# Two attention stages with spiking feed-forward networks over 4096 tokens

A Trainium2 kernel in raw Bass, and a series of changes to it. Each change is traced through the code, then its result is given.

A prelude handles the 4096 tokens in eight groups of 512. The sync queue loads `px` and stores results, the vector engine normalises into `pxn` and splits `pqk` into three bf16 parts, gpsimd computes `prstd`, the tensor engine transposes and projects, and the scalar engine copies PSUM results to SBUF. Two phases then walk 32 tiles of 128 tokens through `iterations`, with score chunks rotating over three 1024-column PSUM buffers and with `bank_f` and `bank_g` taking the smaller products. Each engine runs its own instruction stream, and hand-written semaphore counts order every access across engines. `need` leaves out a wait only when its count is a Python integer of zero or less.

## The inputs

The reference program's inputs, by name, type and shape:

~~~text
L0_attn_a_x: float32 [2, 2048, 256]
L0_attn_a_w_in: float32 [768, 256]
L0_attn_a_b_in: float32 [768]
L0_attn_a_w_out: float32 [256, 256]
L0_attn_a_b_out: float32 [256]
L0_attn_b_Wq: float32 [256, 256]
L0_attn_b_bq: float32 [256]
L0_attn_b_Wk: float32 [256, 256]
L0_attn_b_bk: float32 [256]
L0_attn_b_Wv: float32 [256, 256]
L0_attn_b_bv: float32 [256]
L0_attn_b_temperature: float32 [16, 1, 1]
L0_ffn_W_fc: float32 [1024, 256]
L0_ffn_W_proj: float32 [256, 1024]
~~~

## The kernel

This version passes the check below. Parts that the changes do not touch are left out, as marked.

~~~python
from contextlib import ExitStack
import concourse.bass as bass
from concourse import mybir
FP32 = mybir.dt.float32
BF16 = mybir.dt.bfloat16
ALU = mybir.AluOpType
ACT = mybir.ActivationFunctionType
AX = mybir.AxisListType
P = 128
BATCH, SEQ, D = 2, 2048, 256
H, DH = 16, 16
FF = 1024
KC = D // P
TOK = BATCH * SEQ
T = TOK // P
TPB = SEQ // P
GROUP = 512
NG = TOK // GROUP
SUB = GROUP // P
BANK = 512
CH = 1024
NCH = SEQ // CH
CPT = H * NCH
NBUF = 3
HALF = H // 2
EPS = 1e-5
BETA, THRESHOLD, STEPS = 0.9, 1.0, 5
PARTS = 3
Q_SLOTS = [0, 0, 0, 1, 1, 1, 2, 2]
K_SLOTS = [0, 1, 2, 0, 1, 2, 0, 1]
DRAIN = 3
LIF_OPS = 1 + 5 * (STEPS - 1)
N_PRELUDE_LOADS, N_WEIGHT_LOADS = 3, 10
PROD_AT = [8, 9, 11, 12, 13, 14, 16, 17], [22, 23, 25, 26, 27, 28, 30, 31]
def build(nc, x, w_in, b_in_col, b_in_row, w_out, b_out, wq, bq_col, wkv, bkv_row, temp, w_fc, w_proj, out):
    q_parts = nc.dram_tensor("q_parts", (PARTS, D, TOK), BF16).ap()
    k_parts = nc.dram_tensor("k_parts", (PARTS, D, TOK), BF16).ap()
    v_rows = nc.dram_tensor("v_rows", (TOK, D), FP32).ap()
    x2_rows = nc.dram_tensor("x2_rows", (TOK, D), FP32).ap()
    kb_parts = nc.dram_tensor("kb_parts", (PARTS, TOK, D), BF16).ap()
    vb_parts = nc.dram_tensor("vb_parts", (PARTS, TOK, D), BF16).ap()
    qb_cols = nc.dram_tensor("qb_cols", (T * P, D), FP32).ap()
    ctx = ExitStack()
    with ctx:
        def sb(name, shape, dt=FP32):
            return ctx.enter_context(nc.sbuf_tensor(name, shape, dt))
        def pb(name, shape):
            return ctx.enter_context(nc.psum_tensor(name, shape, FP32))
        def sem(name):
            return ctx.enter_context(nc.semaphore(name))
# ... lines 51 to 54 left out
        def carve(n):
            nonlocal at
            at += n
            return big[:, at - n:at]
# ... lines 59 to 131 left out
        px_loaded, p_stats, p_aggr, p_rstd, p_xn = (sem(n) for n in ("px_loaded", "p_stats", "p_aggr", "p_rstd", "p_xn"))
        p_tr, p_xT, p_qk, p_qkf, p_v, p_vs = (sem(n) for n in ("p_tr", "p_xT", "p_qk", "p_qkf", "p_v", "p_vs"))
        p_split, p_stored = sem("p_split"), sem("p_stored")
        keys_loaded = [sem(f"keys_loaded{b}") for b in range(BATCH)]
        q_loaded = [sem(f"q_loaded{r}") for r in range(2)]
# ... lines 137 to 157 left out
        def need(eng, s, value):
            if not (isinstance(value, int) and value <= 0):
                eng.wait_ge(s, value)
        def stand_alone(eng, *waits):
            waits = [(s, n if isinstance(n, int) else eng.to_reg(n)) for s, n in waits]
            eng.wait_ge(consts, 4)
            for s, n in waits:
                need(eng, s, n)
        def tile_at(it, lag):
            if isinstance(it, int) and not 0 <= it - lag < T:
                return None
            return it - lag
        def iterations(eng, body, cuts=(T,)):
            for it in range(4):
                body(it, it % 2, 0)
            low = 4
            for n, cut in enumerate(cuts):
                with eng.Fori(low, cut, 2) as it:
                    body(it, 0, n)
                    body(it + 1, 1, n)
                low = cut
            for it in range(low, T + DRAIN):
                body(it, it % 2, len(cuts) - 1)
        def chunk_buffer(par, c):
            q, pair = CPT * par + c, 2 * CPT
            if q >= NBUF:
                return q % NBUF, NBUF
            return q, pair + q - max(n for n in range(pair) if n % NBUF == q)
        @block.sync
        def _(sp):
# ... lines 188 to 203 left out
            def load_x(g):
                sp.dma_start(px, x[bass.ds(g * GROUP, GROUP), :].rearrange("(s p) d -> p s d", p=P)).then_inc(px_loaded, 16)
            def store_group(g):
                cols = bass.ds(g * GROUP, GROUP)
                stand_alone(sp, (p_vs, g + 1))
                sp.dma_start(v_rows[cols, :].rearrange("(s p) d -> p s d", p=P), pv_sb).then_inc(p_stored, 16)
                stand_alone(sp, (p_split, 4 * g + 4))
                for a in range(PARTS):
                    sp.dma_start(q_parts[a, :, cols].rearrange("(m p) n -> p m n", p=P), pparts[:, a, 0:KC, :]).then_inc(p_stored, 16)
                    sp.dma_start(k_parts[a, :, cols].rearrange("(m p) n -> p m n", p=P), pparts[:, a, KC:2 * KC, :]).then_inc(p_stored, 16)
            load_x(0)
            for n, (dst, src) in enumerate(loads):
                sp.dma_start(dst, src).then_inc(w_in_loaded if n < N_PRELUDE_LOADS else w_loaded, 16)
            with sp.Fori(0, NG - 1) as g:
                stand_alone(sp, (p_xn, g + 1))
                load_x(g + 1)
                store_group(g)
            store_group(NG - 1)
            sp.wait_ge(p_stored, 16 * 7 * NG)
            sp.wait_ge(p_qk, 4 * NG)
            sp.wait_ge(p_v, NG)
            def load_q(i, par):
                for s in range(8):
                    src = q_parts[Q_SLOTS[s], :, bass.ds(i * P, P)].rearrange("(h d) n -> d h n", d=DH)
                    sp.dma_start(qstack[s * DH:(s + 1) * DH, par, :, :], src).then_inc(q_loaded[par], 16)
# ... lines 229 to 260 left out
            def load_b(i, par):
                for s in range(8):
                    for side, (parts, slots) in enumerate(((kb_parts, Q_SLOTS), (vb_parts, K_SLOTS))):
                        src = parts[slots[s], bass.ds(i * P, P), :].rearrange("(r j) d -> r (j d)", r=DH)
                        sp.dma_start(bstack[s * DH:(s + 1) * DH, par, side, :], src).then_inc(b_loaded[par], 16)
                sp.dma_start(qcol[:, par, :], qb_cols[bass.ds(i * P, P), :]).then_inc(b_loaded[par], 16)
# ... lines 267 to 275 left out
                    stand_alone(sp, (x3_ready, i))
                    sp.dma_start(x2_in[:, :], x2_rows[bass.ds(i * P, P), :]).then_inc(x2_loaded, 16)
                    stand_alone(sp, (prod_added, 4 * i + 4))
                    for g in range(4):
                        sp.dma_start(pieces[:, g, :], prod[32 * g:32 * g + DH, :].rearrange("r (j d) -> r j d", j=8)) \
                          .then_inc(pieces_loaded, 16)
                i = tile_at(it, 3)
                if i is not None:
                    r = (par + 1) % 2
                    stand_alone(sp, (ffn_out, T + i + 1))
                    sp.dma_start(out[bass.ds(i * P, P), :], xout[:, r, :]).then_inc(out_stored[r], 16)
            iterations(sp, phase_b, (T - 2,))
            for r in range(2):
                sp.wait_ge(out_stored[r], 16 * T // 2)
        @block.tensor
        def _(pe):
            mm = nc.tensor.matmul
            def transpose2(dst, src):
                for k in range(KC):
                    last = nc.tensor.transpose(dst[:, k * P:(k + 1) * P], src[:, k * P:(k + 1) * P], ident[:, :])
                return last
            pe.wait_ge(w_in_loaded, 16 * N_PRELUDE_LOADS)
            pe.wait_ge(consts, 4)
            def tr(g):
                pe.wait_ge(p_xn, g + 1)
                need(pe, p_xT, g)
                for k in range(KC):
                    for s in range(SUB):
                        last = nc.tensor.transpose(score[0][:, k * GROUP + s * P:k * GROUP + (s + 1) * P],
                                                   pxn[:, s, k * P:(k + 1) * P], ident[:, :])
                last.then_inc(p_tr, 1)
            def project(g):
                pe.wait_ge(p_xT, g + 1)
                need(pe, p_qkf, g)
                for m in range(2 * KC):
                    dst = score[1 + m // 2][:, (m % 2) * GROUP:(m % 2 + 1) * GROUP]
                    for k in range(KC):
                        last = mm(dst, w_in_sb[:, k, m * P:(m + 1) * P], pxT[:, k, :], start=(k == 0), stop=(k == KC - 1))
                    last.then_inc(p_qk, 1)
                need(pe, p_vs, g)
                for s in range(SUB):
                    dst = (bank_f, bank_g)[s // 2][:, (s % 2) * D:(s % 2 + 1) * D]
                    for k in range(KC):
                        mm(dst, pxT[:, k, s * P:(s + 1) * P], w_in_sb[:, k, 2 * D:3 * D], start=(k == 0), stop=False)
                    last = mm(dst, ones[:, :], bv_row, start=False, stop=True)
                last.then_inc(p_v, 1)
            tr(0)
            tr(1)
            project(0)
            with pe.Fori(1, NG - 1) as g:
                tr(g + 1)
                project(g)
            project(NG - 1)
            pe.wait_ge(p_qkf, NG)
            pe.wait_ge(p_vs, NG)
            pe.wait_ge(w_loaded, 16 * N_WEIGHT_LOADS)
            def ffn_transpose(n):
                pe.wait_ge(ffn_xn, n + 1)
                need(pe, ffn_ysb, n)
                transpose2(bank_f, xn).then_inc(ffn_tr, 1)
            def ffn_up(n, f, part):
                if f % 4 == 0:
                    if part == 0:
                        pe.wait_ge(ffn_xT, n + 1)
                    else:
                        pe.wait_ge(ffn_relu, 2 * n + 1)
                for k in range(KC):
                    last = mm(bank_f[:, (f % 4) * P:(f % 4 + 1) * P], w_fc_sb[:, k, f * P:(f + 1) * P], xnT[:, k, :],
                              start=(k == 0), stop=(k == KC - 1))
                if f % 4 == 3:
                    last.then_inc(ffn_fc, 1)
            def ffn_down(n, f):
                if f == 0:
                    pe.wait_ge(ffn_sq, 2 * n + 2)
                last = mm(bank_f[:, 0:D], hid[:, f * P:(f + 1) * P], w_proj_sb[:, f, :], start=(f == 0), stop=(f == FF // P - 1))
                if f == FF // P - 1:
                    last.then_inc(ffn_y, 1)
            def phase_a(it, par, b):
                i, i1, i3 = tile_at(it, 0), tile_at(it, 1), tile_at(it, 3)
                if isinstance(it, int):
                    b = min(it, T - 1) // TPB
                if i is not None:
                    if isinstance(i, int):
                        pe.wait_ge(q_loaded[par], 128 * (i // 2 + 1))
                    else:
                        pe.wait_ge(q_loaded[par], 64 * (i - par) + 128)
                    pe.wait_ge(keys_loaded[b], 128)
                for c in range(CPT):
                    if i is not None:
                        buf, ago = chunk_buffer(par, c)
                        need(pe, exp_a, CPT * i + c - ago + 1)
                        for k in range(CH // BANK):
                            col = (c % NCH) * CH + k * BANK
                            last = mm(score[buf][:, k * BANK:(k + 1) * BANK], qstack[:, par, c // NCH, :],
                                      keys[:, b, c // NCH, col:col + BANK], start=True, stop=True)
                        last.then_inc(scores_a, 1)
                    if i3 is not None:
# ... lines 373 to 452 left out
                        if c in (3, 4, 6, 7):
                            f = 2 * (3, 4, 6, 7).index(c)
                            ffn_up(T + i2, f, f // 4)
                            ffn_up(T + i2, f + 1, f // 4)
                        if 18 <= c < 22:
                            ffn_down(T + i2, 2 * (c - 18))
                            ffn_down(T + i2, 2 * (c - 18) + 1)
                    if i1 is not None and c in PROD_AT[0]:
                        n = PROD_AT[0].index(c)
                        product(i1, 1, n // 2, n % 2)
                    if i is not None and c in PROD_AT[1]:
                        n = PROD_AT[1].index(c)
                        product(i, 0, n // 2, n % 2)
            iterations(pe, phase_b)
        @block.vector
        def _(dve):
            v = nc.vector
            v.memset(ones[:, :], 1.0).then_inc(consts, 1)
            v.memset(power[:, :], -0.5).then_inc(consts, 1)
            v.memset(qw[:, :, :, :], 0.0).then_inc(consts, 1)
            dve.wait_ge(w_in_loaded, 16 * N_PRELUDE_LOADS)
            v.tensor_scalar(bq_scaled[:, :], bin_col[:, 0:KC], DH ** -0.5, None, ALU.mult).then_inc(bq_ready, 1)
            def norm(g):
                dve.wait_ge(px_loaded, 16 * (g + 1))
                for s in range(SUB):
                    v.bn_stats(pstat[:, s, :], px[:, s, :]).then_inc(p_stats, 1)
                need(dve, p_rstd, 2 * g)
                for s in range(SUB):
                    stand_alone(dve, (p_stats, SUB * g + s + 1))
                    v.bn_aggr(pmv[:, s, :], pstat[:, s, :]).then_inc(p_aggr, 1)
                dve.wait_ge(p_rstd, 2 * g + 2)
                need(dve, p_tr, g)
                dve.wait_ge(p_aggr, SUB * g + SUB)
                for s in range(SUB):
                    last = v.tensor_scalar(pxn[:, s, :], px[:, s, :], pmv[:, s, 0:1], prstd[:, s:s + 1], ALU.subtract, ALU.mult)
                last.then_inc(p_xn, 1)
            def split(g):
                dve.wait_ge(p_qkf, g + 1)
                need(dve, p_stored, 16 * 7 * g)
                v.tensor_copy(pparts[:, 0, :, :], pqk).then_inc(p_split, 1)
                dve.wait_ge(p_split, 4 * g + 1)
                v.tensor_tensor(pres, pqk, pparts[:, 0, :, :], ALU.subtract).then_inc(p_split, 1)
                dve.wait_ge(p_split, 4 * g + 2)
                v.tensor_copy(pparts[:, 1, :, :], pres).then_inc(p_split, 1)
                dve.wait_ge(p_split, 4 * g + 3)
                v.tensor_tensor(pparts[:, 2, :, :], pres, pparts[:, 1, :, :], ALU.subtract).then_inc(p_split, 1)
            norm(0)
            norm(1)
            split(0)
            with dve.Fori(1, NG - 1) as g:
                norm(g + 1)
                split(g)
            split(NG - 1)
            def ffn_norm(n, par, done, count):
                dve.wait_ge(done, count)
                v.bn_stats(st[:, 0, :], xin[:, par, :]).then_inc(ffn_stats, 1)
                stand_alone(dve, (ffn_stats, n + 1), (ffn_xn, n))
                v.bn_aggr(mv[:, 0, :], st[:, 0, :]).then_inc(ffn_mv, 1)
            def ffn_result(n, par, stored, count):
                dve.wait_ge(lif, LIF_OPS * (n + 1))
                need(dve, stored, count)
                v.scalar_tensor_tensor(out=xout[:, par, :], in0=cnt[:, :], scalar=1.0 / STEPS, in1=xin[:, par, :],
                                       op0=ALU.mult, op1=ALU.add).then_inc(ffn_out, 1)
            def phase_a(it, par, _):
                i, i1, i2, i3 = (tile_at(it, n) for n in range(4))
                r1, r3 = 1 - par, 1 - par
                for c in range(CPT):
                    if i is not None:
                        if c == 0:
                            need(dve, att_dlt, i - 1)
                        dve.wait_ge(scores_a, CPT * i + c + 1)
                        v.tensor_reduce(nmax[:, par, c // NCH, c % NCH:c % NCH + 1], score[chunk_buffer(par, c)[0]][:, :],
                                        AX.X, ALU.max, negate=True).then_inc(max_a, 1)
                    if i1 is not None:
                        if c == 0:
                            dve.wait_ge(max_a, CPT * i1 + CPT)
                            need(dve, att_dlt, i1)
                            v.tensor_tensor(nrow[:, :], nmax[:, r1, :, 0], nmax[:, r1, :, 1], ALU.min).then_inc(att_min, 1)
                        if c == 4:
                            dve.wait_ge(att_sum, 2 * i1 + 2)
                            v.reciprocal(rec[:, :], tot[:, :]).then_inc(att_rec, 1)
                        if c == 11:
                            dve.wait_ge(oproj, i1 + 1)
                            need(dve, ffn_out, i1 - 1)
                            if isinstance(i1, int):
                                dve.wait_ge(xv_loaded[r1], 32 * (i1 // 2 + 1))
                            else:
                                dve.wait_ge(xv_loaded[r1], 16 * (i1 - r1) + 32)
                            v.tensor_tensor(xin[:, r1, :], bank_g[:, 0:D], xa[:, r1, :], ALU.add).then_inc(ffn_x1, 1)
                        if c == 12:
                            ffn_norm(i1, r1, ffn_x1, i1 + 1)
                    if i3 is not None and c == 5:
                        dve.wait_ge(ffn_out, i3 + 1)
                        v.bn_stats(st[:, 1, :], xout[:, r3, :]).then_inc(qkv_stats, 1)
                        stand_alone(dve, (qkv_stats, i3 + 1), (qkv_xn, i3))
                        v.bn_aggr(mv[:, 1, :], st[:, 1, :]).then_inc(qkv_mv, 1)
                    if i2 is not None and c == 24:
# ... lines 550 to 552 left out
            def row_min(i, par, half):
                t0 = HALF * half
                dve.wait_ge(max_b, CPT * i + CPT // 2 * (half + 1))
                need(dve, w_dlt, 2 * i + half)
                v.tensor_tensor(nrow[:, 0:HALF], nmax[:, par, t0:t0 + HALF, 0], nmax[:, par, t0:t0 + HALF, 1], ALU.min) \
                    .then_inc(w_min, 1)
            def row_rec(i, half):
                dve.wait_ge(w_sum, 2 * (2 * i + half) + 2)
                v.reciprocal(rec[:, 0:HALF], tot[:, 0:HALF]).then_inc(w_rec, 1)
            def phase_b(it, par, _):
                i, i1, i2, i3 = (tile_at(it, n) for n in range(4))
                for c in range(CPT):
                    if i is not None:
                        if c == 0:
                            need(dve, w_dlt, 2 * (i - 1))
                            if isinstance(i, int) and i == 0:
                                dve.wait_ge(att_dlt, T)
                        dve.wait_ge(scores_b, CPT * i + c + 1)
                        v.tensor_reduce(nmax[:, par, c // NCH, c % NCH:c % NCH + 1], score[chunk_buffer(par, c)[0]][:, :],
                                        AX.X, ALU.max, negate=True).then_inc(max_b, 1)
                    if i1 is not None:
                        if c == 0:
                            row_min(i1, 1 - par, 1)
                        if c == 4:
                            row_rec(i1, 1)
                        for sc in range(4):
                            if c == PROD_AT[0][2 * sc + 1] + 1:
                                dve.wait_ge(prod_ready, 8 * i1 + 4 + sc + 1)
                                dve.wait_ge(prod_kept, 4 * i1 + sc + 1)
                                cols = prod[:, sc * BANK:(sc + 1) * BANK]
                                v.tensor_tensor(cols, bank_g[:, :], cols, ALU.add).then_inc(prod_added, 1)
                        if c == CPT - 1:
                            ffn_norm(T + i1, 1 - par, x3_ready, i1 + 1)
                    if i is not None:
                        if c == 16:
                            row_min(i, par, 0)
                        if c == 20:
                            row_rec(i, 0)
                    if i3 is not None and c == 26:
                        if isinstance(i3, int) and i3 < 2:
                            dve.wait_ge(x2_stored[1 - par], 16 * T // 2)
                            dve.wait_ge(qkv_xn, T)
                        ffn_result(T + i3, 1 - par, out_stored[1 - par], 8 * (i3 - (1 - par)))
            iterations(dve, phase_b)
        @block.scalar
        def _(act):
            a = nc.scalar
            act.wait_ge(bq_ready, 1)
            act.wait_ge(w_in_loaded, 16 * N_PRELUDE_LOADS)
            def group(g):
                act.wait_ge(p_tr, g + 1)
                need(act, p_v, g)
                for k in range(KC):
                    last = a.activation(pxT[:, k, :], score[0][:, k * GROUP:(k + 1) * GROUP], ACT.Copy)
                last.then_inc(p_xT, 1)
                need(act, p_split, 4 * g)
                for m in range(2 * KC):
                    act.wait_ge(p_qk, 4 * g + m + 1)
                    src = score[1 + m // 2][:, (m % 2) * GROUP:(m % 2 + 1) * GROUP]
                    if m < KC:
                        last = a.activation(pqk[:, m, :], src, ACT.Identity, bias=bq_scaled[:, m:m + 1], scale=DH ** -0.5)
                    else:
                        last = a.activation(pqk[:, m, :], src, ACT.Identity, bias=bin_col[:, m:m + 1])
                last.then_inc(p_qkf, 1)
                act.wait_ge(p_v, g + 1)
                need(act, p_stored, 16 * 7 * g)
                a.activation(pv_sb[:, 0:2, :], bank_f[:, :].rearrange("p (s d) -> p s d", s=2), ACT.Copy)
                a.activation(pv_sb[:, 2:4, :], bank_g[:, :].rearrange("p (s d) -> p s d", s=2), ACT.Copy).then_inc(p_vs, 1)
            group(0)
            with act.Fori(1, NG) as g:
                group(g)
            def ffn_columns(n):
                act.wait_ge(ffn_tr, n + 1)
                need(act, ffn_fc, 2 * n)
                a.activation(xnT[:, :, :], bank_f[:, 0:D].rearrange("p (k n) -> p k n", k=KC), ACT.Copy).then_inc(ffn_xT, 1)
            def ffn_act(n, part):
                act.wait_ge(ffn_fc, 2 * n + part + 1)
                if part == 0:
                    need(act, ffn_y, n)
                a.activation(hid[:, part * BANK:(part + 1) * BANK], bank_f[:, :], ACT.Relu).then_inc(ffn_relu, 1)
            def ffn_take(n):
                act.wait_ge(ffn_y, n + 1)
                need(act, lif, LIF_OPS * n)
                a.activation(y[:, :], bank_f[:, 0:D], ACT.Copy).then_inc(ffn_ysb, 1)
            act.wait_ge(w_loaded, 16 * N_WEIGHT_LOADS)
            def phase_a(it, par, _):
                i, i1, i3 = tile_at(it, 0), tile_at(it, 1), tile_at(it, 3)
                for c in range(CPT):
                    if i is not None:
                        if c == 0:
                            need(act, att_sum, 2 * (i - 1))
                        act.wait_ge(max_a, CPT * i + c + 1)
                        s = score[chunk_buffer(par, c)[0]]
                        a.activation(s[:, :], s[:, :], ACT.Exp, bias=nmax[:, par, c // NCH, c % NCH:c % NCH + 1],
                                     accum_out=esum[:, par, c // NCH, c % NCH:c % NCH + 1]).then_inc(exp_a, 1)
                    if i1 is not None:
                        if c == 2:
                            act.wait_ge(att_dlt, i1 + 1)
                            need(act, att_sum, 2 * i1)
                            a.activation(fac[:, :, :], dlt[:, :, :], ACT.Exp).then_inc(att_fac, 1)
                        if c == 7:
                            act.wait_ge(opt_tr, i1 + 1)
                            a.activation(optT[:, :, :], bank_g[:, 0:D].rearrange("p (k n) -> p k n", k=KC), ACT.Copy) \
                                .then_inc(opt_T, 1)
                        if c == 16:
                            ffn_columns(i1)
                        if c == 19:
                            ffn_act(i1, 0)
                        if c == 22:
                            ffn_act(i1, 1)
                        if c == 30:
                            ffn_take(i1)
                    if i3 is not None:
                        r = 1 - par
                        if c == 13:
                            act.wait_ge(qkv_tr, i3 + 1)
                            need(act, qkv_q, i3)
                            a.activation(xn2T[:, :, :], bank_g[:, 0:D].rearrange("p (k n) -> p k n", k=KC), ACT.Copy) \
# ... lines 671 to 684 left out
            def row_fac(i, half):
                act.wait_ge(w_dlt, 2 * i + half + 1)
                need(act, w_qw, 2 * i + half)
                a.activation(fac[:, 0:HALF, :], dlt[:, 0:HALF, :], ACT.Exp).then_inc(w_fac, 1)
            def phase_b(it, par, _):
                i, i1, i2 = tile_at(it, 0), tile_at(it, 1), tile_at(it, 2)
                for c in range(CPT):
                    if i is not None:
                        if c == 0:
                            need(act, w_sum, 2 * 2 * (i - 1))
                            if isinstance(i, int) and i == 0:
                                act.wait_ge(att_sum, 2 * T)
                            need(act, prod_ready, 8 * (i - 1) + 4)
                        if c == CPT // 2:
                            need(act, prod_ready, 8 * i)
                        act.wait_ge(max_b, CPT * i + c + 1)
                        a.activation(expo[:, c // NCH, (c % NCH) * CH:(c % NCH + 1) * CH], score[chunk_buffer(par, c)[0]][:, :],
                                     ACT.Exp, bias=nmax[:, par, c // NCH, c % NCH:c % NCH + 1],
                                     accum_out=esum[:, par, c // NCH, c % NCH:c % NCH + 1]).then_inc(exp_b, 1)
                    if i1 is not None and c == 2:
                        row_fac(i1, 1)
                    if i2 is not None:
                        if c == 2:
                            ffn_columns(T + i2)
                        if c == 5:
                            ffn_act(T + i2, 0)
                        if c == 8:
                            ffn_act(T + i2, 1)
                        if c == 27:
                            ffn_take(T + i2)
                    if i is not None:
                        if c == 17:
                            row_fac(i, 0)
                        for sc in range(4):
                            if c == min(PROD_AT[1][2 * sc + 1] + 1, CPT - 1):
                                act.wait_ge(prod_ready, 8 * i + sc + 1)
                                need(act, pieces_loaded, 16 * 4 * i)
                                a.activation(prod[:, sc * BANK:(sc + 1) * BANK], bank_g[:, :], ACT.Copy).then_inc(prod_kept, 1)
            iterations(act, phase_b)
        @block.gpsimd
        def _(pool):
            g_ = nc.gpsimd
            g_.memset(ident[:, :], 0.0).then_inc(ident0, 1)
            pool.wait_ge(ident0, 1)
            g_.affine_select(out=ident[:, :], in_=ident[:, :], compare_op=ALU.not_equal, fill=1.0, base=0,
                             pattern=[[-1, P]], channel_multiplier=1).then_inc(consts, 1)
            pool.wait_ge(consts, 4)
            def group_rstd(g):
                stand_alone(pool, (p_aggr, SUB * g + SUB), (p_xn, g))
                g_.tensor_scalar(pvar, pmv[:, :, 1], EPS, 0.0, ALU.add, ALU.add).then_inc(p_rstd, 1)
                pool.wait_ge(p_rstd, 2 * g + 1)
                g_.tensor_tensor(prstd, pvar, power[:, 0:SUB], ALU.pow).then_inc(p_rstd, 1)
            group_rstd(0)
            with pool.Fori(1, NG) as g:
                group_rstd(g)
            def normalise(n, which, got, step, dst, src, free, count):
                stand_alone(pool, (got, n + 1))
                g_.tensor_scalar(var[:, which:which + 1], mv[:, which, 1:2], EPS, 0.0, ALU.add, ALU.add).then_inc(step, 1)
                pool.wait_ge(step, 2 * n + 1)
                g_.tensor_tensor(rstd[:, which:which + 1], var[:, which:which + 1], power[:, 0:1], ALU.pow).then_inc(step, 1)
                stand_alone(pool, (step, 2 * n + 2), (free, count))
                return g_.tensor_scalar(dst, src, mv[:, which, 0:1], rstd[:, which:which + 1], ALU.subtract, ALU.mult)
            def square(n, part):
                pool.wait_ge(ffn_relu, 2 * n + part + 1)
                h = hid[:, part * BANK:(part + 1) * BANK]
                g_.tensor_tensor(h, h, h, ALU.mult).then_inc(ffn_sq, 1)
            def neuron(n, steps):
                def op(k, ins):
                    ins.then_inc(lif, 1)
                    stand_alone(pool, (lif, LIF_OPS * n + k))
                for step in steps:
                    k = 5 * (step - 2) + 1
                    if step == 1:
                        stand_alone(pool, (ffn_ysb, n + 1), (ffn_out, n))
                        op(1, g_.tensor_scalar(cnt[:, :], y[:, :], THRESHOLD, 0.0, ALU.is_gt, ALU.add))
                        continue
                    last_mem, last_spk = (y, cnt) if step == 2 else (mem, spk)
                    op(k + 1, g_.tensor_scalar(mem[:, :], last_mem[:, :], BETA, 0.0, ALU.mult, ALU.add))
                    op(k + 2, g_.tensor_tensor(mem[:, :], mem[:, :], y[:, :], ALU.add))
                    op(k + 3, g_.tensor_tensor(mem[:, :], mem[:, :], last_spk[:, :], ALU.subtract))
                    op(k + 4, g_.tensor_scalar(spk[:, :], mem[:, :], THRESHOLD, 0.0, ALU.is_gt, ALU.add))
                    op(k + 5, g_.tensor_tensor(cnt[:, :], cnt[:, :], spk[:, :], ALU.add))
            def spread(ap, m):
                return ap.unsqueeze(2).broadcast_to([P, ap.shape[1], m])
            def normalise_rows(i, par):
                pool.wait_ge(att_min, i + 1)
                g_.tensor_tensor(dlt[:, :, :], spread(nrow[:, :], NCH), nmax[:, par, :, :], ALU.subtract).then_inc(att_dlt, 1)
                pool.wait_ge(att_fac, i + 1)
                pool.wait_ge(exp_a, CPT * i + CPT)
                g_.tensor_tensor(sume[:, :, :], esum[:, par, :, :], fac[:, :, :], ALU.mult).then_inc(att_sum, 1)
                pool.wait_ge(att_sum, 2 * i + 1)
                g_.tensor_tensor(tot[:, :], sume[:, :, 0], sume[:, :, 1], ALU.add).then_inc(att_sum, 1)
                pool.wait_ge(att_rec, i + 1)
                g_.tensor_tensor(wgt[:, :, :], sume[:, :, :], spread(rec[:, :], NCH), ALU.mult).then_inc(att_step, 1)
                pool.wait_ge(att_step, 2 * i + 1)
                g_.tensor_tensor(wsum[:, :], wgt[:, :, 0], wgt[:, :, 1], ALU.add).then_inc(att_step, 1)
                pool.wait_ge(att_step, 2 * i + 2)
                if isinstance(i, int):
                    pool.wait_ge(xv_loaded[par], 32 * (i // 2 + 1))
                else:
                    pool.wait_ge(xv_loaded[par], 16 * (i - par) + 32)
                need(pool, opt_tr, i)
                g_.tensor_tensor(opt.rearrange("p (h d) -> p h d", h=H), va[:, par, :].rearrange("p (h d) -> p h d", h=H),
                                 spread(wsum[:, :], DH), ALU.mult).then_inc(att_opt, 1)
            def split_kv(i):
                stand_alone(pool, (qkv_kvf, i + 1), (parts_stored, 16 * 2 * PARTS * i))
                g_.tensor_scalar(kvparts[:, 0, :], kvf, 1.0, 0.0, ALU.mult, ALU.add).then_inc(qkv_split, 1)
                pool.wait_ge(qkv_split, 4 * i + 1)
                g_.tensor_tensor(kvres, kvf, kvparts[:, 0, :], ALU.subtract).then_inc(qkv_split, 1)
                stand_alone(pool, (qkv_split, 4 * i + 2))
                g_.tensor_scalar(kvparts[:, 1, :], kvres, 1.0, 0.0, ALU.mult, ALU.add).then_inc(qkv_split, 1)
                pool.wait_ge(qkv_split, 4 * i + 3)
                g_.tensor_tensor(kvparts[:, 2, :], kvres, kvparts[:, 1, :], ALU.subtract).then_inc(qkv_split, 1)
# ... lines 798 to 837 left out
            def add_pieces(i, par):
                pool.wait_ge(x2_loaded, 16 * (i + 1))
                pool.wait_ge(pieces_loaded, 16 * 4 * (i + 1))
                need(pool, ffn_out, T + i - 1)
                for g in range(4):
                    src = x2_in[:, :] if g == 0 else xin[:, par, :]
                    ins = g_.tensor_tensor(xin[:, par, :], src, pieces[:, g, :], ALU.add)
                    if g < 3:
                        ins.then_inc(x3_step, 1)
                        pool.wait_ge(x3_step, 3 * i + g + 1)
                ins.then_inc(x3_ready, 1)
# ... lines 849 to 866 left out
_NAMES = ["x", "w_in", "b_in_col", "b_in_row", "w_out", "b_out", "wq", "bq_col", "wkv", "bkv_row", "temp", "w_fc", "w_proj"]
def kernel(**inputs):
    import numpy as np
    import concourse.bacc as bacc
    from concourse.bass_utils import run_bass_kernel_spmd as run
    a = {n: np.asarray(v) for n, v in inputs.items()}
    w_in = a["L0_attn_a_w_in"].reshape(H, 3, DH, D).transpose(1, 0, 2, 3).reshape(3 * D, D)
# ... lines 874 to 891 left out
    for name in _NAMES:
        arrays["in_" + name] = np.ascontiguousarray(laid[name])
        args.append(nc.dram_tensor("in_" + name, arrays["in_" + name].shape, FP32, kind="ExternalInput").ap())
    out = nc.dram_tensor("out", (BATCH, SEQ, D), FP32, kind="ExternalOutput").ap()
# ... lines 896 to 899 left out
~~~

## The check

Each version is built for the chip and then run in the instruction-level simulator with its race detector on. The run must end, and the outputs must be finite and agree with the reference within bounds. A version can fail by a data race (a PSUM bank conflict among them), a semaphore race, a deadlock, NaN or inf, wrong values, a read of memory that it has not written, or a refusal by the build. The simulator fills memory that was never written with NaN and refuses most reads of bytes that still belong to an earlier tile.

## Change 1, to the kernel above

~~~diff
--- before.py
+++ after.py
@@ -320,9 +320,7 @@
                     last = mm(dst, ones[:, :], bv_row, start=False, stop=True)
                 last.then_inc(p_v, 1)
             tr(0)
-            tr(1)
-            project(0)
-            with pe.Fori(1, NG - 1) as g:
+            with pe.Fori(0, NG - 1) as g:
                 tr(g + 1)
                 project(g)
             project(NG - 1)
@@ -497,9 +495,7 @@
                 dve.wait_ge(p_split, 4 * g + 3)
                 v.tensor_tensor(pparts[:, 2, :, :], pres, pparts[:, 1, :, :], ALU.subtract).then_inc(p_split, 1)
             norm(0)
-            norm(1)
-            split(0)
-            with dve.Fori(1, NG - 1) as g:
+            with dve.Fori(0, NG - 1) as g:
                 norm(g + 1)
                 split(g)
             split(NG - 1)
@@ -599,13 +595,13 @@
             a = nc.scalar
             act.wait_ge(bq_ready, 1)
             act.wait_ge(w_in_loaded, 16 * N_PRELUDE_LOADS)
-            def group(g):
+            with act.Fori(0, NG) as g:
                 act.wait_ge(p_tr, g + 1)
-                need(act, p_v, g)
+                act.wait_ge(p_v, g)
                 for k in range(KC):
                     last = a.activation(pxT[:, k, :], score[0][:, k * GROUP:(k + 1) * GROUP], ACT.Copy)
                 last.then_inc(p_xT, 1)
-                need(act, p_split, 4 * g)
+                act.wait_ge(p_split, 4 * g)
                 for m in range(2 * KC):
                     act.wait_ge(p_qk, 4 * g + m + 1)
                     src = score[1 + m // 2][:, (m % 2) * GROUP:(m % 2 + 1) * GROUP]
@@ -615,12 +611,9 @@
                         last = a.activation(pqk[:, m, :], src, ACT.Identity, bias=bin_col[:, m:m + 1])
                 last.then_inc(p_qkf, 1)
                 act.wait_ge(p_v, g + 1)
-                need(act, p_stored, 16 * 7 * g)
+                act.wait_ge(p_stored, 16 * 7 * g)
                 a.activation(pv_sb[:, 0:2, :], bank_f[:, :].rearrange("p (s d) -> p s d", s=2), ACT.Copy)
                 a.activation(pv_sb[:, 2:4, :], bank_g[:, :].rearrange("p (s d) -> p s d", s=2), ACT.Copy).then_inc(p_vs, 1)
-            group(0)
-            with act.Fori(1, NG) as g:
-                group(g)
             def ffn_columns(n):
                 act.wait_ge(ffn_tr, n + 1)
                 need(act, ffn_fc, 2 * n)
@@ -729,14 +722,11 @@
             g_.affine_select(out=ident[:, :], in_=ident[:, :], compare_op=ALU.not_equal, fill=1.0, base=0,
                              pattern=[[-1, P]], channel_multiplier=1).then_inc(consts, 1)
             pool.wait_ge(consts, 4)
-            def group_rstd(g):
+            with pool.Fori(0, NG) as g:
                 stand_alone(pool, (p_aggr, SUB * g + SUB), (p_xn, g))
                 g_.tensor_scalar(pvar, pmv[:, :, 1], EPS, 0.0, ALU.add, ALU.add).then_inc(p_rstd, 1)
                 pool.wait_ge(p_rstd, 2 * g + 1)
                 g_.tensor_tensor(prstd, pvar, power[:, 0:SUB], ALU.pow).then_inc(p_rstd, 1)
-            group_rstd(0)
-            with pool.Fori(1, NG) as g:
-                group_rstd(g)
             def normalise(n, which, got, step, dst, src, free, count):
                 stand_alone(pool, (got, n + 1))
                 g_.tensor_scalar(var[:, which:which + 1], mv[:, which, 1:2], EPS, 0.0, ALU.add, ALU.add).then_inc(step, 1)
~~~

The first passes that the tensor, vector, scalar and gpsimd engines ran ahead of their prelude loops become pass 0 of those loops, with the scalar and gpsimd bodies inlined. Two things are to be checked: whether every wait whose count is zero at `g` equal to 0 is legal and passes at once, and whether `tr`, `project`, `norm` and `split` keep their order for every group from 0 to `NG - 1`.

`need` drops a wait only for a Python integer, so a count built from the loop variable is always emitted. At `g` equal to 0 the register counts that hold zero are `p_qkf` and `p_vs` in `project`, `p_stored` in `split`, `p_v`, `p_split` and `p_stored` on the scalar engine, and `p_xn` on gpsimd. The form is not new: the scalar loop already waited on `4 * g + m + 1`. A semaphore standing at 0 satisfies a greater-or-equal test against 0, so all seven pass at once. Each guards a buffer against its previous group, and group 0 has none.

`NG` is 8, so `Fori(0, NG - 1)` runs `g` from 0 to 6. The tensor engine issues `tr(0)`, `tr(1)`, `project(0)`, and so on to `tr(7)`, `project(6)`, `project(7)`. The vector engine issues `norm(0)`, `norm(1)`, `split(0)`, through `norm(7)`, `split(6)`, `split(7)`. The scalar and gpsimd loops cover 0 to 7. Every group appears once and in the former order, so all counts end where their waiters expect them.

Verdict: it passes the check.

Result: the version passed the check.

## Change 2, to the kernel above

~~~diff
--- before.py
+++ after.py
@@ -320,9 +320,7 @@
                     last = mm(dst, ones[:, :], bv_row, start=False, stop=True)
                 last.then_inc(p_v, 1)
             tr(0)
-            tr(1)
-            project(0)
-            with pe.Fori(1, NG - 1) as g:
+            with pe.Fori(0, NG - 1) as g:
                 tr(g + 1)
                 project(g)
             project(NG - 1)
~~~

The tensor engine's separate `tr(1)` and `project(0)` are folded into its prelude loop, which now starts at 0. Two things are to be checked: whether the waits on `p_qkf` and `p_vs` in `project` pass at once when their register count is zero, and whether `tr(g + 1)` still waits on `p_xT` until `score[0]` has been read for group `g`.

`project` calls `need(pe, p_qkf, g)` and `need(pe, p_vs, g)`. With `g` a loop variable both waits are emitted, and on the first pass the register holds 0 while both semaphores stand at 0 or more. They pass at once. Group 0 is the first to fill `score[1]`, `score[2]`, `bank_f` and `bank_g`, so nothing of an earlier group is lost. On pass 1 both counts are 1, which the scalar engine gives after reading group 0 from those banks.

`tr(g + 1)` calls `need(pe, p_xT, g + 1)`, which is 1 on the first pass. The scalar engine raises `p_xT` once per group, on the last copy from `score[0]` into `pxT`, so a count of `g + 1` means group `g` has been read. Its own earlier waits for that group are `p_tr` at `g + 1` and `p_v` at `g`. These come from `tr(g)` and `project(g - 1)`, both issued ahead of `tr(g + 1)`, and the loop issues the same calls in the same order as before, so no circle forms. The loop runs 0 to 6, and `project(NG - 1)` closes group 7.

Verdict: it passes the check.

Result: the version passed the check.

## Change 3, to the kernel above

~~~diff
--- before.py
+++ after.py
@@ -497,9 +497,7 @@
                 dve.wait_ge(p_split, 4 * g + 3)
                 v.tensor_tensor(pparts[:, 2, :, :], pres, pparts[:, 1, :, :], ALU.subtract).then_inc(p_split, 1)
             norm(0)
-            norm(1)
-            split(0)
-            with dve.Fori(1, NG - 1) as g:
+            with dve.Fori(0, NG - 1) as g:
                 norm(g + 1)
                 split(g)
             split(NG - 1)
~~~

The vector engine's separate `norm(1)` and `split(0)` are folded into its prelude loop, which now starts at 0. Two things are to be checked: whether the wait on `p_stored` in `split` passes at once when its register count is zero, and whether `norm(g + 1)` still waits for the right `p_rstd` and `p_tr` counts before it overwrites `pmv` and `pxn`.

In `split` the count is `16 * 7 * g`, an expression of the loop variable, so `need` emits the wait. On the first pass it compares `p_stored` with 0 and passes at once; `pparts` has not been written for any earlier group. On pass 1 it asks for 112. `store_group(0)` issues one store of `pv_sb` and six of `pparts`, seven DMAs of 16 each, so 112 means the parts of group 0 have been read out.

`norm(g + 1)` asks for `p_rstd` of `2 * (g + 1)` before `bn_aggr`. The gpsimd engine raises `p_rstd` twice per group, and its read of `pmv` for group `g` carries the first of the two. The vector engine's own reads of `pmv` for group `g` stand earlier on its queue than the `bn_stats` of group `g + 1`, whose `p_stats` increments it waits for before each `bn_aggr`.

Before writing `pxn` it asks for `p_rstd` of `2 * (g + 1) + 2` and `p_tr` of `g + 1`, raised by the last transpose of `tr(g)`. At `g` equal to 0 these are 2, 4 and 1, exactly the counts for group 1.

Verdict: it passes the check.

Result: the version passed the check.

## Change 4, to the kernel above

~~~diff
--- before.py
+++ after.py
@@ -729,14 +729,11 @@
             g_.affine_select(out=ident[:, :], in_=ident[:, :], compare_op=ALU.not_equal, fill=1.0, base=0,
                              pattern=[[-1, P]], channel_multiplier=1).then_inc(consts, 1)
             pool.wait_ge(consts, 4)
-            def group_rstd(g):
+            with pool.Fori(0, NG) as g:
                 stand_alone(pool, (p_aggr, SUB * g + SUB), (p_xn, g))
                 g_.tensor_scalar(pvar, pmv[:, :, 1], EPS, 0.0, ALU.add, ALU.add).then_inc(p_rstd, 1)
                 pool.wait_ge(p_rstd, 2 * g + 1)
                 g_.tensor_tensor(prstd, pvar, power[:, 0:SUB], ALU.pow).then_inc(p_rstd, 1)
-            group_rstd(0)
-            with pool.Fori(1, NG) as g:
-                group_rstd(g)
             def normalise(n, which, got, step, dst, src, free, count):
                 stand_alone(pool, (got, n + 1))
                 g_.tensor_scalar(var[:, which:which + 1], mv[:, which, 1:2], EPS, 0.0, ALU.add, ALU.add).then_inc(step, 1)
~~~

The gpsimd engine's `group_rstd` function and its separate call for group 0 are replaced by one loop from 0 to `NG` with the body inlined. Two things are to be checked: whether the `p_xn` wait in `stand_alone` passes at once when its register holds zero, and whether `p_rstd` reaches `2 * g + 2` for every group that `norm` waits on.

`stand_alone` turns `SUB * g + SUB` and `g` into registers, waits for `consts` to reach 4, then passes each pair to `need`, which emits both waits because neither count is a Python integer. On the first pass they ask for `p_aggr` of 4 and `p_xn` of 0. The four `bn_aggr` of `norm(0)` give the 4, and a `p_xn` standing at 0 meets the second test at once. From pass 1 on, `p_xn` of `g` means the subtract-and-multiply of group `g - 1` has read `prstd`, so it may be overwritten.

Each pass raises `p_rstd` twice, once after writing `pvar` and once after writing `prstd`, with `pool.wait_ge(p_rstd, 2 * g + 1)` between them. Eight passes take it from 0 to 16, and pass `g` ends at `2 * g + 2`, the count `norm(g)` waits for. Before its `bn_aggr`, `norm(g)` asks `p_rstd` for no more than `2 * g`, and `p_xn` of `g` comes from `norm(g - 1)`. Neither engine therefore waits on something the other issues later.

Verdict: it passes the check.

Result: the version passed the check.

## Change 5, on top of change 1

~~~diff
--- before.py
+++ after.py
@@ -722,7 +722,7 @@
             g_.affine_select(out=ident[:, :], in_=ident[:, :], compare_op=ALU.not_equal, fill=1.0, base=0,
                              pattern=[[-1, P]], channel_multiplier=1).then_inc(consts, 1)
             pool.wait_ge(consts, 4)
-            with pool.Fori(0, NG) as g:
+            def group_rstd(g):
                 stand_alone(pool, (p_aggr, SUB * g + SUB), (p_xn, g))
                 g_.tensor_scalar(pvar, pmv[:, :, 1], EPS, 0.0, ALU.add, ALU.add).then_inc(p_rstd, 1)
                 pool.wait_ge(p_rstd, 2 * g + 1)
~~~

The header of the gpsimd engine's prelude loop becomes the definition of a function `group_rstd`, with the same body. Two things are to be checked: whether `prstd` is written and `p_rstd` is raised twice for every group that `norm` waits on, and whether the `p_aggr` and `p_xn` waits still order `pvar` and `prstd` against the vector engine.

The two lines ending in `.then_inc(p_rstd, 1)` now sit in the body of `def group_rstd(g):`. A Python function emits instructions only when it is called. The version it starts from has no function of that name, its loop having held the body inline, and the diff adds a definition but no call. So gpsimd emits neither the write of `pvar` nor the write of `prstd`, and `p_rstd` stays at 0.

The `p_aggr` and `p_xn` waits lie in the same body and are not emitted either. The vector engine runs `norm(0)`: four `bn_stats`, then four `bn_aggr` that bring `p_aggr` to 4. It next reaches `dve.wait_ge(p_rstd, 2 * g + 2)`, which asks for 2 against 0, ahead of any read of the unwritten `prstd`.

That wait holds back `p_xn`. The tensor engine needs `p_xn` of 1 in `tr(0)`, the sync queue needs the same before `load_x(1)`, and the scalar engine needs `p_tr` of 1. On gpsimd, `normalise_rows` waits for `att_min`, which the vector engine raises only after its prelude. Every engine is left waiting.

Verdict: it deadlocks.

Result: the version deadlocked.

~~~text
DeadlockException: Deadlock detected!
simulate(): machine quiescent with 22 timeline(s) still parked — deadlock:
  The program has branches, so an instruction said to be still to come may never run.
  Core 0: DVE is stuck at I-3890 (EventSemaphore, just before kernel.py:485): p_rstd (Sem112) is 0 and must be >= 2. Nothing found on this core adds to it.
  Core 0: PL is stuck at I-7038 (TensorTensor, kernel.py:761): att_min (Sem
~~~
